# A change to a kernel

A Trainium2 kernel in raw Bass. Each change is traced through the code before it is run; then its result is given, and at the end why.

## The reference

~~~python
import numpy as np
import jax
import jax.numpy as jnp
def _softmax(x, axis=-1):
    return jax.nn.softmax(x, axis=axis)
def _gelu(x):
    return jax.nn.gelu(x, approximate=True)
def _silu(x):
    return jax.nn.silu(x)
def _sigmoid(x):
    return jax.nn.sigmoid(x)
def _layernorm(x, axis=-1, eps=1e-05):
    m = jnp.mean(x, axis=axis, keepdims=True)
    v = jnp.var(x, axis=axis, keepdims=True)
    return (x - m) / jnp.sqrt(v + eps)
def _scatter_add(tgt, idx, src, axis=0):
    return tgt.at[idx].add(src)
def _segment_sum(src, seg, n):
    return jax.ops.segment_sum(src, seg, n)
kernel_name = 'mk_cond_resid_d1_seqx_r4_9cdeb0'
def setup_inputs(seed: int=0):
    np.random.seed(seed)
    _w = jnp.asarray
    def _rec_inputs():
        import jax
        import jax.numpy as jnp
        _rk = jax.random.key(seed)
        x = -0.0003929 + 0.9999 * jax.random.normal(jax.random.fold_in(_rk, 1), (64, 64, 256), jnp.float32)
        _lenS = 64 - jax.random.randint(jax.random.fold_in(_rk, 7), (64,), 0, max(1, 64 // 4) + 1, jnp.int32)
        _lenS2 = 64 - jax.random.randint(jax.random.fold_in(_rk, 8), (64,), 0, max(1, 64 // 4) + 1, jnp.int32)
        itok_B_0_63 = jax.random.randint(jax.random.fold_in(_rk, 11), (64,), 0, 64, jnp.int32)
        return (x, itok_B_0_63)
    x, itok_B_0_63 = _rec_inputs()
    def _L0_cond_setup():
        import jax, jax.numpy as jnp
        import numpy as np
        NUM_CATEGORIES = 64
        INPUT_DIM = 256
        HIDDEN_DIM = 256
        B = 64
        S = 64
        key = jax.random.key(seed)
        kx, kc, kw = jax.random.split(key, 3)
        x = jax.random.normal(kx, (B, S, INPUT_DIM), dtype=jnp.float32)
        cat_ids = jax.random.randint(kc, (B,), 0, NUM_CATEGORIES, dtype=jnp.int32)
        W = 0.02 * jax.random.normal(kw, (NUM_CATEGORIES, INPUT_DIM, HIDDEN_DIM), dtype=jnp.float32)
        b = jnp.zeros((NUM_CATEGORIES, HIDDEN_DIM), dtype=jnp.float32)
        return {'x': x, 'cat_ids': cat_ids, 'W': W, 'b': b}
    _L0_cond_all = _L0_cond_setup()
    _L0_cond_in = {k: v for k, v in _L0_cond_all.items() if k in ('W', 'b')}
    del _L0_cond_all
    return {'x': x, 'itok_B_0_63': itok_B_0_63, 'L0_cond_W': _L0_cond_in['W'], 'L0_cond_b': _L0_cond_in['b']}
def reference(x, itok_B_0_63, L0_cond_W, L0_cond_b):
    import jax
    import jax.numpy as jnp
    def _L0_cond_ref(x, cat_ids, W, b):
        import jax, jax.numpy as jnp
        import numpy as np
        NUM_CATEGORIES = 64
        INPUT_DIM = 256
        HIDDEN_DIM = 256
        B = 64
        S = 64
        selected_W = W[cat_ids]
        selected_b = b[cat_ids]
        out = jnp.einsum('bsd,bdh->bsh', x, selected_W) + selected_b[:, None, :]
        return out
    x = x + _L0_cond_ref(x, itok_B_0_63, L0_cond_W, L0_cond_b)
    return x
_drawn_inputs = setup_inputs
def setup_inputs(seed=0):
    import zlib
    import numpy as np
    out = dict(_drawn_inputs(seed))
    spreads = {'L0_cond_b': (0.0, 0.1)}
    factors = {}
    for name, (base, spread) in spreads.items():
        noise = np.random.default_rng([zlib.crc32(name.encode()), seed]).standard_normal(out[name].shape)
        drawn = base * np.exp(spread * noise) if base else spread * noise
        out[name] = jnp.asarray(drawn.astype(out[name].dtype))
    for name, factor in factors.items():
        out[name] = (out[name] * factor).astype(out[name].dtype)
    return out
~~~

## The kernel

This version passes the check below.

~~~python
import concourse.bass as bass
from concourse import mybir
from contextlib import ExitStack
def conditional_residual(nc, x, cat_ids, w, bias, out):
    f32, bf16, i32 = mybir.dt.float32, mybir.dt.bfloat16, mybir.dt.int32
    ALU = mybir.AluOpType
    ACT = mybir.ActivationFunctionType
    P = 128
    B, S, D = x.shape
    C, _, H = w.shape
    E = D // P
    J = 2
    G = P * J // S
    M = P // G
    GROUPS = B // G
    PAIRS = GROUPS // 2
    W_RING = 3
    XT_RING = 3
    OUT_BANKS = 6
    IN_FLIGHT = 16
    DIRECT = G
    PARTS = 3
    BAND = 32
    BANDS = B // BAND
    MATRIX = E * H
    ABSENT = C * D * H
    TOP = 189
    x_dram = x.rearrange("(g b) (s j) d -> (b s) g (j d)", b=G, j=J)
    out_dram = out.rearrange("(g b) (s j) d -> (b s) g (j d)", b=G, j=J)
    with ExitStack() as ctx:
        def sb(name, shape, dt):
            return ctx.enter_context(nc.sbuf_tensor(name, shape, dt))
        def ps(name, shape, dt):
            return ctx.enter_context(nc.psum_tensor(name, shape, dt))
        def sem(name):
            return ctx.enter_context(nc.semaphore(name))
        w_sb = sb("w_sb", [P, B * MATRIX], f32)
        w_ring = sb("w_ring", [P, W_RING, G, E, H], f32)
        x_sb = sb("x_sb", [P, GROUPS, J, D], f32)
        xt_sb = sb("xt_sb", [P, XT_RING, 2, J, E, P], f32)
        ids_all = sb("ids_all", [C, B], i32)
        ids_diagonal = sb("ids_diagonal", [B, B], f32)
        ids_col = sb("ids_col", [B, 1], f32)
        after = sb("after", [B, B], f32)
        not_before = sb("not_before", [B, B], f32)
        same = sb("same", [B, B], bf16)
        exponent = sb("exponent", [B, 1], i32)
        weight = sb("weight", [B, 1], i32)
        counters = sb("counters", [B, 33], bf16)
        base_row = sb("base_row", [1, B], f32)
        source_row = sb("source_row", [1, B], i32)
        first_exponent = sb("first_exponent", [33, B], i32)
        slot_row = sb("slot_row", [33, 2, B // 2], i32)
        category = sb("category", [C, 1], f32)
        off_diagonal = sb("off_diagonal", [P, P], f32)
        ident = sb("ident", [P, P], f32)
        table = sb("table", [C, H], f32)
        has_category = sb("has_category", [C, BANDS, PARTS, BAND], f32)
        rest = w_sb[0:PARTS * BAND, (B - 2) * MATRIX:(B - 1) * MATRIX].rearrange("p (n h) -> p n h", n=BANDS)
        low = w_sb[0:PARTS * BAND, (B - 1) * MATRIX:B * MATRIX].rearrange("p (n h) -> p n h", n=BANDS)
        mid = sb("mid", [PARTS * BAND, BANDS, H], bf16)
        bias_parts = sb("bias_parts", [PARTS * BAND, BANDS, H], bf16)
        off_band = sb("off_band", [PARTS * BAND, BAND], f32)
        own_rows = sb("own_rows", [PARTS * BAND, BAND, M], bf16)
        xt_ps = ps("xt_ps", [P, 2, J, E, P], f32)
        out_ps = [ps(f"out_ps{n}", [P, J, H], f32) for n in range(OUT_BANKS)]
        count_ps = out_ps[3]
        gather_ps = [out_ps[4 + n][0:PARTS * BAND, 0, :] for n in range(BANDS)]
        ids_loaded = sem("ids_loaded")
        ids_col_made = sem("ids_col_made")
        table_loaded = sem("table_loaded")
        after_made = sem("after_made")
        exponent_made = sem("exponent_made")
        off_diagonal_made = sem("off_diagonal_made")
        category_made = sem("category_made")
        off_band_made = sem("off_band_made")
        counters_step = sem("counters_step")
        not_before_made = sem("not_before_made")
        ident_made = sem("ident_made")
        base_made = sem("base_made")
        same_made = sem("same_made")
        counted = sem("counted")
        source_made = sem("source_made")
        first_read = sem("first_read")
        slots_made = sem("slots_made")
        own_rows_made = sem("own_rows_made")
        has_category_made = sem("has_category_made")
        bias_gathered = sem("bias_gathered")
        split_step = sem("split_step")
        bias_split = sem("bias_split")
        x_head_loaded = [sem(f"x_head_loaded{g}") for g in range(2)]
        x_loaded = [sem(f"x_loaded{m}") for m in range(PAIRS)]
        w_loaded = [sem(f"w_loaded{n}") for n in range(B)]
        w_copied = [sem("w_copied_by_act"), sem("w_copied_by_dve")]
        transposed = sem("transposed")
        xt_ready = sem("xt_ready")
        multiplied = sem("multiplied")
        added = sem("added")
        stored = sem("stored")
        block = ctx.enter_context(nc.Block())
        def values(eng, row, top):
            return nc.values_load_multi_w_load_instructions(
                row, engines=[eng.engine], min_val=0, max_val=top,
                skip_runtime_bounds_check_because="made on the chip from category numbers, which are below C")[1]
        def slot(at):
            return w_sb[:, bass.ds(at, MATRIX)]
        def load_x(eng, m):
            eng.dma_start(x_sb[:, 2 * m:2 * m + 2].rearrange("p g j d -> p g (j d)"),
                          x_dram[:, 2 * m:2 * m + 2]).then_inc(x_loaded[m], 16)
        def rows_ps(g, j):
            bank = g if g < GROUPS - 1 else g + j
            return out_ps[bank % OUT_BANKS][:, j]
        def copy_weights(eng, copy, mine, g):
            if g == 0:
                eng.wait_ge(slots_made, 1)
            slots = values(eng, slot_row[32:33, mine, 2 * g:2 * g + 2], (B - 1) * MATRIX)
            if g >= W_RING:
                eng.wait_ge(multiplied, g - W_RING + 1)
            for b in range(G):
                eng.wait_ge(w_loaded[g * G + b], 16)
                if b % 2 == mine:
                    copy(w_ring[:, g % W_RING, b].rearrange("p e h -> p (e h)"), slot(slots[b // 2])).then_inc(w_copied[mine], 1)
        @block.sync
        def _(sp):
            sp.dma_start(ids_all[:, :], cat_ids.rearrange("(o b) -> o b", o=1).to_broadcast([C, B])).then_inc(ids_loaded, 16)
            def load_matrix(n, at, **how):
                if n >= IN_FLIGHT:
                    sp.wait_ge(w_loaded[n - IN_FLIGHT], 16)
                sp.dma_start(w_sb[:, n * MATRIX:(n + 1) * MATRIX], bass.AP(w.tensor, at, [[MATRIX, P], [1, MATRIX]]), **how).then_inc(w_loaded[n], 16)
            sp.wait_ge(ids_loaded, 16)
            ids = values(sp, ids_all[0:1, 0:DIRECT], C - 1)
            for n in range(DIRECT):
                load_matrix(n, ids[n] * (D * H))
            load_x(sp, 2)
            sp.wait_ge(source_made, 1)
            for start, end in ((DIRECT, 8), (8, 16), (16, 32), (32, 48), (48, 64)):
                sources = values(sp, source_row[0:1, start:end], C * ABSENT)
                for n in range(start, end):
                    if n == B - 2:
                        sp.wait_ge(bias_split, BANDS)
                    load_matrix(n, sources[n - start], bounds_check="skip_entire_dma")
                    m, at = divmod(n, 2 * G)
                    if at == G - 1 and m + 2 < PAIRS:
                        load_x(sp, m + 2)
            for m in range(PAIRS - 1):
                sp.wait_ge(added, 2 * m + 2)
                sp.dma_start(out_dram[:, 2 * m:2 * m + 2], x_sb[:, 2 * m:2 * m + 2].rearrange("p g j d -> p g (j d)")).then_inc(stored, 16)
            sp.wait_ge(added, GROUPS - 1)
            sp.dma_start(out_dram[:, GROUPS - 2], x_sb[:, GROUPS - 2].rearrange("p j d -> p (j d)")).then_inc(stored, 16)
            for j in range(J):
                sp.wait_ge(added, GROUPS + j)
                sp.dma_start(out_dram[:, GROUPS - 1, j * D:(j + 1) * D], x_sb[:, GROUPS - 1, j]).then_inc(stored, 16)
            sp.wait_ge(stored, 16 * (PAIRS - 1 + 1 + J))
        @block.scalar
        def _(act):
            for g in range(2):
                act.dma_start(x_sb[:, g].rearrange("p j d -> p (j d)"), x_dram[:, g]).then_inc(x_head_loaded[g], 16)
            act.dma_start(table[:, :], bias).then_inc(table_loaded, 16)
            load_x(act, 1)
            def copy(dst, src):
                return nc.scalar.activation(dst, src, ACT.Copy)
            def copy_transposes(m):
                act.wait_ge(transposed, 2 * m + 2)
                if m >= XT_RING:
                    act.wait_ge(multiplied, 2 * (m - XT_RING) + 2)
                copy(xt_sb[:, m % XT_RING].rearrange("p g j e s -> p (g j e s)"), xt_ps[:].rearrange("p g j e s -> p (g j e s)")).then_inc(xt_ready, 1)
            copy_transposes(0)
            copy_transposes(1)
            copy_weights(act, copy, 0, 0)
            copy_weights(act, copy, 0, 1)
            for m in range(PAIRS):
                for g in (2 * m + 2, 2 * m + 3):
                    if g < GROUPS:
                        copy_weights(act, copy, 0, g)
                if m + 2 < PAIRS:
                    copy_transposes(m + 2)
        @block.gpsimd
        def _(pool):
            def count(out, columns, step, multiplier, base=0):
                return nc.gpsimd.iota(out, pattern=[[step, columns]], base=base, channel_multiplier=multiplier,
                                      allow_small_or_imprecise_dtypes=True)
            count(after[:], B, 1, -1).then_inc(after_made, 1)
            count(exponent[:], 1, 0, -2, TOP).then_inc(exponent_made, 1)
            count(off_diagonal[:], P, -1, 1).then_inc(off_diagonal_made, 1)
            count(category[:], 1, 0, 1).then_inc(category_made, 1)
            for part in range(PARTS):
                if part == 0:
                    pool.wait_ge(category_made, 1)
                else:
                    pool.wait_ge(off_band_made, part)
                count(off_band[part * BAND:(part + 1) * BAND, :], BAND, -1, 1).then_inc(off_band_made, 1)
        @block.vector
        def _(dve):
            nc.vector.memset(counters[:], 0.0).then_inc(counters_step, 1)
            dve.wait_ge(after_made, 1)
            nc.vector.tensor_scalar(not_before[:], after[:], 0.0, None, ALU.is_ge).then_inc(not_before_made, 1)
            dve.wait_ge(exponent_made, 1)
            nc.vector.tensor_scalar(weight[:], exponent[:], 23, None, ALU.logical_shift_left).then_inc(counters_step, 1)
            dve.wait_ge(counters_step, 2)
            nc.vector.memset(counters[:, 0:1], 1.0).then_inc(counters_step, 1)
            nc.vector.tensor_copy(counters[:, 32:33], weight[:].bitcast(f32)).then_inc(counters_step, 1)
            dve.wait_ge(off_diagonal_made, 1)
            nc.vector.tensor_scalar(ident[:], off_diagonal[:], 0.0, None, ALU.is_equal).then_inc(ident_made, 1)
            dve.wait_ge(off_band_made, PARTS)
            nc.vector.tensor_scalar(own_rows[:], off_band[:].unsqueeze(2).to_broadcast([PARTS * BAND, BAND, M]),
                                    0.0, None, ALU.is_equal).then_inc(own_rows_made, 1)
            dve.wait_ge(not_before_made, 1)
            dve.wait_ge(ids_loaded, 16)
            dve.wait_ge(ident_made, 1)
            nc.vector.tensor_tensor_reduce(out=ids_diagonal[:], in0=ids_all[0:B, :], in1=ident[0:B, 0:B], scale=1.0, scalar=0.0,
                                           op0=ALU.mult, op1=ALU.add, accum_out=ids_col[:]).then_inc(ids_col_made, 1)
            dve.wait_ge(ids_col_made, 1)
            nc.vector.scalar_tensor_tensor(out=same[:], in0=ids_all[0:B, :], scalar=ids_col[:, 0:1], in1=not_before[:],
                                           op0=ALU.is_equal, op1=ALU.mult).then_inc(same_made, 1)
            nc.vector.tensor_scalar(base_row[:], ids_all[0:1, :], float(D * H), -float(ABSENT), ALU.mult, ALU.add).then_inc(base_made, 1)
            dve.wait_ge(base_made, 1)
            dve.wait_ge(counted, 1)
            nc.vector.scalar_tensor_tensor(out=source_row[:], in0=count_ps[0:1, 0, 0:B], scalar=float(ABSENT), in1=base_row[:],
                                           op0=ALU.mult, op1=ALU.add).then_inc(source_made, 1)
            nc.vector.tensor_scalar(first_exponent[32:33, :], count_ps[32:33, 0, 0:B].bitcast(i32), 23, None,
                                    ALU.logical_shift_right).then_inc(first_read, 1)
            dve.wait_ge(category_made, 1)
            for n in range(BANDS):
                ids = ids_all[:, n * BAND:(n + 1) * BAND].unsqueeze(1).to_broadcast([C, PARTS, BAND])
                nc.vector.tensor_scalar(has_category[:, n], ids, category[:, 0:1], None, ALU.is_equal).then_inc(has_category_made, 1)
            dve.wait_ge(first_read, 1)
            nc.vector.tensor_scalar(slot_row[32:33], first_exponent[32:33, :].rearrange("o (i half) -> o half i", half=2),
                                    -float(MATRIX // 2), float(TOP * MATRIX // 2), ALU.mult, ALU.add).then_inc(slots_made, 1)
            def split_bias(n):
                step = 4 * n
                parts = bias_parts[:, n]
                dve.wait_ge(bias_gathered, n + 1)
                nc.vector.tensor_copy(parts, gather_ps[n]).then_inc(split_step, 1)
                dve.wait_ge(split_step, step + 1)
                nc.vector.tensor_tensor(rest[:, n], gather_ps[n], parts, ALU.subtract).then_inc(split_step, 1)
                dve.wait_ge(split_step, step + 2)
                nc.vector.tensor_copy(mid[:, n], rest[:, n]).then_inc(split_step, 1)
                dve.wait_ge(split_step, step + 3)
                nc.vector.tensor_tensor(low[:, n], rest[:, n], mid[:, n], ALU.subtract).then_inc(split_step, 1)
                nc.vector.tensor_copy(parts[BAND:2 * BAND], mid[BAND:2 * BAND, n])
                dve.wait_ge(split_step, step + 4)
                nc.vector.tensor_copy(parts[2 * BAND:3 * BAND], low[2 * BAND:3 * BAND, n]).then_inc(bias_split, 1)
            def add_x(g):
                if g < GROUPS - 1:
                    dve.wait_ge(multiplied, g + 1)
                    nc.vector.tensor_tensor(x_sb[:, g], out_ps[g % OUT_BANKS][:], x_sb[:, g], ALU.add).then_inc(added, 1)
                else:
                    for j in range(J):
                        dve.wait_ge(multiplied, GROUPS + j)
                        nc.vector.tensor_tensor(x_sb[:, g, j], rows_ps(g, j), x_sb[:, g, j], ALU.add).then_inc(added, 1)
            copy_weights(dve, nc.vector.tensor_copy, 1, 0)
            split_bias(0)
            copy_weights(dve, nc.vector.tensor_copy, 1, 1)
            for g in range(GROUPS):
                add_x(g)
                if g + 2 < GROUPS:
                    copy_weights(dve, nc.vector.tensor_copy, 1, g + 2)
                if g == 1:
                    split_bias(1)
        @block.tensor
        def _(pe):
            def transpose_pair(m):
                if m > 0:
                    pe.wait_ge(x_loaded[m], 16)
                    pe.wait_ge(xt_ready, m)
                for half in range(2):
                    if m == 0:
                        pe.wait_ge(x_head_loaded[half], 16)
                    for j in range(J):
                        for e in range(E):
                            made = nc.tensor.transpose(xt_ps[:, half, j, e, :], x_sb[:, 2 * m + half, j, e::E], ident[:])
                    made.then_inc(transposed, 1)
            def own_bias(g, first):
                band, at = g * G // BAND, g * G % BAND
                if g >= OUT_BANKS:
                    pe.wait_ge(added, g - OUT_BANKS + (2 if g == GROUPS - 1 else 1))
                rows = own_rows[:, at:at + G, :]
                if g == GROUPS - 1:
                    for j in range(J):
                        nc.tensor.matmul(rows_ps(g, j), rows, bias_parts[:, band, :], start=True, stop=False, skip_group_check=True)
                    return None
                return nc.tensor.matmul(out_ps[g % OUT_BANKS][:], rows,
                                        bias_parts[:, band, :].unsqueeze(1).to_broadcast([PARTS * BAND, J, H]),
                                        start=first, stop=not first, skip_group_check=True)
            def products(g, bias_first):
                pe.wait_ge(xt_ready, g // 2 + 1)
                for half in range(2):
                    pe.wait_ge(w_copied[half], 2 * g + 2)
                for j in range(J):
                    for e in range(E):
                        for b in range(G):
                            made = nc.tensor.matmul(rows_ps(g, j)[b * M:(b + 1) * M],
                                                    xt_sb[:, g // 2 % XT_RING, g % 2, j, e, b * M:(b + 1) * M],
                                                    w_ring[:, g % W_RING, b, e, :],
                                                    start=not bias_first and j == 0 and e == 0,
                                                    stop=bias_first and e == E - 1, skip_group_check=True)
                    if g == GROUPS - 1 or (bias_first and j == J - 1):
                        made.then_inc(multiplied, 1)
            def gather_bias(n):
                pe.wait_ge(has_category_made, n + 1)
                nc.tensor.matmul(gather_ps[n], has_category[:, n].rearrange("c p b -> c (p b)"), table[:],
                                 start=True, stop=True).then_inc(bias_gathered, 1)
            pe.wait_ge(counters_step, 4)
            pe.wait_ge(same_made, 1)
            nc.tensor.matmul(count_ps[0:33, 0, 0:B], counters[:], same[:], start=True, stop=True).then_inc(counted, 1)
            pe.wait_ge(ident_made, 1)
            transpose_pair(0)
            pe.wait_ge(table_loaded, 16)
            gather_bias(0)
            transpose_pair(1)
            for g in range(2):
                products(g, False)
            pe.wait_ge(own_rows_made, 1)
            pe.wait_ge(bias_split, 1)
            for g in range(2):
                own_bias(g, False).then_inc(multiplied, 1)
            transpose_pair(2)
            gather_bias(1)
            for m in range(1, PAIRS):
                if m == 2:
                    pe.wait_ge(bias_split, BANDS)
                for g in (2 * m, 2 * m + 1):
                    own_bias(g, True)
                for g in (2 * m, 2 * m + 1):
                    products(g, True)
                if m + 2 < PAIRS:
                    transpose_pair(m + 2)
_INS = ["x", "itok_B_0_63", "L0_cond_W", "L0_cond_b"]
def kernel(**inputs):
    import numpy as np
    import concourse.bacc as bacc
    from concourse import mybir as mb
    from concourse.bass_utils import run_bass_kernel_spmd
    nc = bacc.Bacc("TRN2", target_bir_lowering=False, num_devices=1)
    arrays, args = {}, []
    for name in _INS:
        a = np.ascontiguousarray(inputs[name])
        arrays[f"in_{name}"] = a
        args.append(nc.dram_tensor(f"in_{name}", a.shape, mb.dt.from_np(a.dtype), kind="ExternalInput").ap())
    shape, dtype = inputs["x"].shape, np.dtype("float32")
    out = nc.dram_tensor("out", shape, mb.dt.from_np(dtype), kind="ExternalOutput").ap()
    conditional_residual(nc, *args, out)
    return run_bass_kernel_spmd(nc, [arrays], core_ids=[0]).results[0]["out"]
~~~

## The check

Each version is built for the chip and then run in the instruction-level simulator with its race detector on. The run must end, and the outputs must be finite and agree with the reference within bounds. A version can fail by a data race, a semaphore race, a deadlock, NaN or inf, wrong values, a read of memory that it has not written, or a refusal by the build. The simulator fills memory that was never written with NaN and refuses most reads of bytes that still belong to an earlier tile.

## Change 1, to the kernel above

~~~diff
--- before.py
+++ after.py
@@ -131,7 +131,6 @@
             ids = values(sp, ids_all[0:1, 0:DIRECT], C - 1)
             for n in range(DIRECT):
                 load_matrix(n, ids[n] * (D * H))
-            load_x(sp, 2)
             sp.wait_ge(source_made, 1)
             for start, end in ((DIRECT, 8), (8, 16), (16, 32), (32, 48), (48, 64)):
                 sources = values(sp, source_row[0:1, start:end], C * ABSENT)
@@ -139,9 +138,6 @@
                     if n == B - 2:
                         sp.wait_ge(bias_split, BANDS)
                     load_matrix(n, sources[n - start], bounds_check="skip_entire_dma")
-                    m, at = divmod(n, 2 * G)
-                    if at == G - 1 and m + 2 < PAIRS:
-                        load_x(sp, m + 2)
             for m in range(PAIRS - 1):
                 sp.wait_ge(added, 2 * m + 2)
                 sp.dma_start(out_dram[:, 2 * m:2 * m + 2], x_sb[:, 2 * m:2 * m + 2].rearrange("p g j d -> p g (j d)")).then_inc(stored, 16)
@@ -189,6 +185,9 @@
                 else:
                     pool.wait_ge(off_band_made, part)
                 count(off_band[part * BAND:(part + 1) * BAND, :], BAND, -1, 1).then_inc(off_band_made, 1)
+            for m in range(2, PAIRS):
+                pool.wait_ge(w_loaded[2 * G * (m - 2)], 16)
+                load_x(pool, m)
         @block.vector
         def _(dve):
             nc.vector.memset(counters[:], 0.0).then_inc(counters_step, 1)
~~~

### Trace

1. Hunks in order.
 - Hunk 1 removes `load_x(sp, 2)`: the write of `x_sb[:, 4:6]` and the increment of `x_loaded[2]` on SP.
 - Hunk 2 removes `load_x(sp, m + 2)` from SP's weight loop: writes of `x_sb[:, 6:16]` and increments of `x_loaded[3]` to `x_loaded[7]`.
 - Hunk 3 adds to gpsimd, after the iotas, a wait on `w_loaded[2 * G * (m - 2)]` and `load_x(pool, m)` for m = 2..7.

2. Constants: G = 128*2/64 = 4, M = 32, GROUPS = 16, PAIRS = 8, MATRIX = 512. Are all pairs still loaded, once each? Pair 0 comes from Act's two `x_head_loaded` DMAs and pair 1 from `load_x(act, 1)`. The old SP loop fired at n = 11, 19, 27, 35, 43 for pairs 3..7 (n = 3 precedes the loop, hence the separate pair 2). The new loop runs m = 2..7. Each `x_loaded[m]` has one DMA adding 16, so `pe.wait_ge(x_loaded[m], 16)` has a single way to be met.

3. Which weights does Pool wait for? m = 2 uses index 0, m = 3 uses 8, m = 5 uses 24, m = 7 uses 40. All lie within the 64 semaphores, and `load_matrix` increments each by 16 once. With repeated categories, some loads n >= 4 are skipped through `skip_entire_dma`. Would such a skip strand Pool? `copy_weights` waits on every one of the same semaphores, skipped loads included, and SP's own `sp.wait_ge(w_loaded[n - IN_FLIGHT], 16)` does too, so the semaphore must reach 16 on a skip. No clear exists, so a second waiter takes nothing from the first.

4. Can Pool's waits close a cycle? `w_loaded[0]` needs only `ids_loaded`. Indices 8 to 40 need SP past `source_made` and earlier weight loads. `source_made` comes from DVE after `counted`, whose PE matmul waits on `counters_step` and `same_made`; neither involves x pairs 2..7. Pool's iotas precede its new waits, so `after_made`, `category_made` and `off_band_made` are not delayed.

5. SP's only compute-dependent wait in the weight stream is at n = 62, for `bias_split` 2. That needs DVE's `split_bias(1)`, then PE's `gather_bias(1)`, which follows `transpose_pair(2)`. That transpose needs `x_loaded[2]` and `xt_ready` 2. Pool issues pair 2 after matrix 0, and Act's first two `copy_transposes` supply `xt_ready` 2. PE supplies `multiplied` 1 and 2 from the two `own_bias` calls before it, allowing `add_x(0)` and `add_x(1)`. Thus n = 62 is reachable. The last added wait, matrix 40, lies before 62, so pair 7 does not depend on the hold.

6. Does any reader touch `x_sb` before Pool's DMA lands? First readers are `transpose_pair(m)`: m = 2 before the main loop, m = 3 at the end of trip 1, m = 7 at the end of trip 5. Each waits `x_loaded[m]` at 16. The Trainium skill's page on DMA says only the full 16 means all data landed, for SWDGE as well. That is the threshold used.

7. DVE does not wait on `x_loaded`. Could `add_x(4)` overwrite `x_sb[:, 4]` while the load is live? It waits `multiplied` 5, which PE posts from products(4) after `transpose_pair(2)` has waited on the load. The last group waits `multiplied` 16 and 17, later than `transpose_pair(7)`. Both the read and the in-place write are ordered.

8. SP's stores formerly shared a queue with loads 2..7; was that needed? The store of pair 2 waits `added` 6, which follows DVE's additions to groups 4 and 5, PE's matmuls, and `x_loaded[2]`. The chain crosses engines by semaphores and needs no queue order. Loads from Pool hit distinct two-group slices, so their mutual completion order is irrelevant.

9. Is the operand legal from gpsimd? Source and destination are both f32, without transpose: partition 128, g of 2, 512 contiguous elements. Dim 0 alone steps partitions in SBUF. That gives 256 data runs of 2 KiB each way per DMA, a small count, six DMAs. No tensor is added, so allocation does not grow. Pool touches no PSUM.

10. The SBUF page of the Trainium skill warns that DVE two-port ops starve SWDGE descriptor generation. `tensor_copy` of f32 weights can hold the pair. Does that stop progress? The lock lasts one instruction, and when DVE waits on PE it holds none. It costs time only.

11. The removed SP lines carried no wait; `load_matrix` order and register values stay. Riskiest new access: Pool's write of `x_sb[:, 4:6]` against PE's transpose and DVE's in-place add. `pe.wait_ge(x_loaded[m], 16)` with the `multiplied` chain closes it. The forecast is a pass.

Verdict before the run: it passes the check (chance of passing: 93 in 100).

### Result

The version passed the check. It also gave the right result on a Trainium2 chip.

## Why change 1 passed

A near version deadlocked:

~~~text
DeadlockException: Deadlock detected!
simulate(): machine quiescent with 13 timeline(s) still parked — deadlock:
  Core 0: PE is stuck at I-1292 (EventSemaphore, just before kernel.py:267): x_loaded2 (Sem126) is 0 and must be >= 16. Nothing found on this core adds to it.
  Core 0: PL is stuck at I-1659 (EventSemaphore, just after kernel.py:176): barrier_Pool_Activation_PE_DVE_SP_gather (Sem96) is 0 and must be >= 4. SP I-1656 (Drain, just after kernel.py:148) would add 1, but comes 16 instructions after I-430, where SP is stuck; 3 more instructions would add to it.
[cut]
~~~

From that version to this one:

~~~diff
--- before.py
+++ after.py
@@ -186,4 +186,7 @@
                     pool.wait_ge(off_band_made, part)
                 count(off_band[part * BAND:(part + 1) * BAND, :], BAND, -1, 1).then_inc(off_band_made, 1)
+            for m in range(2, PAIRS):
+                pool.wait_ge(w_loaded[2 * G * (m - 2)], 16)
+                load_x(pool, m)
         @block.vector
         def _(dve):
~~~

The change takes x pairs 2 to 7 off SP, so the kernel depends on some other engine raising `x_loaded[2]` to `x_loaded[7]`. The lines that keep it right are the added Pool loop `for m in range(2, PAIRS)`, with `pool.wait_ge(w_loaded[2 * G * (m - 2)], 16)` and `load_x(pool, m)`.

The near version lacks exactly those lines. Its message says PE is stuck because `x_loaded2` is 0, must be at least 16, and "Nothing found on this core adds to it". That is PE's `pe.wait_ge(x_loaded[m], 16)` in `transpose_pair(2)`. SP is stuck too; likely at the wait on `bias_split` before matrix 62, since `gather_bias(1)` stands behind `transpose_pair(2)` on PE.

With the loop, each semaphore gets one increment of 16. Pool's last wait is on `w_loaded[40]`, and SP issues matrix 40 before its `bias_split` wait at n = 62, so no cycle forms through that wait. PE reads each pair only after the full 16, which the Trainium skill's DMA page gives as the sign that all data landed. DVE's in-place add follows PE through `multiplied`. The rule, from the code and the message: each awaited semaphore needs an increment that can be reached.

The trace in hindsight. The forecast was right. Steps 2, 3, 5 and 6 decided it: one load per pair, waits on matrices 0 to 40, the hold at n = 62, and the threshold of 16.

Recounted: indices 0, 8, 16, 24, 32, 40; old triggers 11, 19, 27, 35, 43; 256 runs of 1,024 f32 elements would be 4 KiB, but with g of 2 and j d of 512 each run is 2 KiB.

Step 4 holds: neither `counters_step` nor `same_made` involves x pairs 2..7. Step 5 says too much in "SP's only compute-dependent wait in the weight stream": `sp.wait_ge(source_made, 1)`, between matrices 3 and 4, is another. Step 4 had covered it, so the conclusion stands. 

Step 3 inferred the semaphore rise on a skipped DMA from existing waits; the run settles that doubt in the simulator, and the separate correct chip result supports it there.

To carry over. When DMAs move to another engine's queue, check that every awaited semaphore still has its increment, and that the new queue's own waits are met before any point where the old engine waits on consumers of that data.
